# A transformer stack: three attentions, routed expert mixtures, recurrent memory, adapted linears

A Trainium2 kernel in raw Bass, and a series of changes to it. Each change is traced through the code, then its result is given.

The kernel runs `B` sequences one after another; each of the five engines has its own instruction stream with a loop over the sequences, and semaphores order the streams. In the causal attention the vector engine splits queries and keys into bf16 parts in `b_parts`, and DMAs issued by sync and gpsimd spread them over the rows of `b_qs` and `b_ks`, which gpsimd fills first. The tensor engine computes scores for the row maxima, then transposed scores with the negated maxima as extra rows, and the scalar engine takes the exponentials. The later mixed attention uses the columns of `FREG` and `V` again, and the phases share one arena carved anew for each. Sync clears most semaphores per sequence, the `a_`, `f_`, `b_` and `c_` ones after `front_done` reaches 4 and the rest after `sequence_ended` reaches 4.

## The inputs

The reference program's inputs, by name, type and shape:

~~~text
L0_attn_a_x: float32 [8, 512, 128]
L0_attn_a_proj: float32 [16, 8, 32]
L0_attn_a_w_qkv: float32 [384, 128]
L0_attn_a_w_out: float32 [128, 128]
L0_attn_a_b_out: float32 [128]
L0_attn_a_gamma: float32 [128]
L0_attn_a_beta: float32 [128]
L0_attn_a_w1: float32 [512, 128]
L0_attn_a_b1: float32 [512]
L0_attn_a_w2: float32 [128, 512]
L0_attn_a_b2: float32 [128]
L0_attn_b_qkv_w: float32 [384, 128]
L0_attn_b_qkv_b: float32 [384]
L0_attn_b_proj_w: float32 [128, 128]
L0_attn_b_proj_b: float32 [128]
L0_ffn_prototypes: float32 [32, 128]
L0_ffn_B: float32 [32, 16, 128]
L0_ffn_A: float32 [32, 128, 16]
L0_ffn_bias: float32 [32, 128]
L0_ffn_temp: float32 []
L1_attn_a_W_in: float32 [128, 416]
L1_attn_a_conv_k: float32 [4, 1, 160]
L1_attn_a_theta: float32 [1, 1, 32, 4, 8]
L1_attn_a_decay_slopes: float32 [28]
L1_attn_a_anchor_slopes: float32 [4]
L1_attn_a_score_scale: float32 [32]
L1_attn_a_W_re: float32 [4, 4]
L1_attn_a_W_im: float32 [4, 4]
L1_attn_a_norm_scale: float32 [8]
L1_attn_a_W_out: float32 [128, 128]
L1_attn_b_w_qkv: float32 [128, 3072]
L1_attn_b_w_o: float32 [1024, 128]
L1_attn_b_log_p: float32 [16, 1, 1]
L1_attn_b_log_a: float32 [16, 1, 1]
L1_attn_b_w1: float32 [32, 32]
L1_attn_b_b1: float32 [32]
L1_attn_b_w2: float32 [32, 16]
L1_attn_b_b2: float32 [16]
L1_ffn_W: float32 [128, 128]
L1_ffn_b: float32 [128]
L1_ffn_lora_down: float32 [4, 100]
L1_ffn_lora_up: float32 [50, 4]
L1_ffn_down_aux: float32 [100, 128]
L1_ffn_up_aux: float32 [128, 50]
~~~

## The kernel

This version passes the check below. Parts that the changes do not touch are left out, as marked.

~~~python
from contextlib import ExitStack
import numpy as np
import concourse.bass as bass
from concourse import mybir
F32 = mybir.dt.float32
BF16 = mybir.dt.bfloat16
U32 = mybir.dt.uint32
ALU = mybir.AluOpType
ACT = mybir.ActivationFunctionType
AX = mybir.AxisListType
P = 128
D = 128
T = 512
TT = T // P
EPS_LN = 1e-5
A_HEADS, A_F = 16, 32
A_HD = D // A_HEADS
A_FEATS = A_HEADS * A_F
A_HIDDEN = 4 * D
EPS_ATTN = 1e-8
N_EXPERT, RANK = 32, 16
B_HEADS = 16
B_HD = D // B_HEADS
QUARTER = P // 4
B_SCALE = float(1.0 / np.sqrt(B_HD))
C_K, C_KQ, C_ANCHOR, C_M, C_TAPS = 32, 4, 4, 8, 4
C_H = D // C_K
C_CHUNKS = C_K * C_H * C_M // P
MAGIC = 1.5 * 2.0 ** 23
TWO_PI = 6.283185
HALF_PI = 1.5707963
E_HEADS, E_HD = 16, 64
E_CH = 2 * E_HEADS
QROWS = P // E_HEADS
STEP = 32
TABLE = T + STEP
GROUPS = P // QROWS
E_SCALE = 1.0 / 8.0
MASKED = -1e30
TWO_BF16_ONES = float(np.array([0x3F803F80], np.uint32).view(np.float32)[0])
PARTS = {
# ... lines 42 to 55 left out
WIDTH = {g: sum(n for _, n in parts) for g, parts in PARTS.items()}
ROWS = [("ones", P), ("a_bo", D), ("a_b2", D), ("b_bv", D), ("b_bo", D), ("d_b", D)]
ROW_WIDTH = sum(n for _, n in ROWS)
SETUP_KERPLE, SETUP_DVE = 19, 24
E_PROJ = 5 * E_HEADS * E_HD
def build(nc, x, w_a, w_f, w_b, w_c, w_d, w_e, w_proj, rows, out, last=8):
    B = x.shape[0]
    weights_in = dict(a=w_a, f=w_f, b=w_b, c=w_c, d=w_d, e=w_e)
    ctx = ExitStack()
    with ctx:
        def sb(name, cols, dt=F32, parts=P):
            shape = [parts] + (list(cols) if type(cols) in (tuple, list) else [cols])
            return ctx.enter_context(nc.sbuf_tensor(name, shape, dt))
        def sem(name):
            return ctx.enter_context(nc.semaphore(name))
        W, weight_tiles = {}, {}
        ARENA = 4096 * 2 + 8192
# ... lines 73 to 98 left out
        X = sb("x", (TT, D))
        XN = sb("x_normed", (TT, D))
        XT = sb("x_normed_feature", T)
# ... lines 102 to 106 left out
        V = sb("e_values", (TT, E_HEADS, E_HD))
# ... lines 108 to 110 left out
        FREG = sb("mixed_scores", (GROUPS, T))
        proj = FREG[:, :, :].rearrange("p g j -> p (g j)")[:, 0:E_PROJ]
        def carve():
            at = [0]
            def take(*shape):
# ... lines 116 to 121 left out
                if len(shape) == 3:
                    v = v.rearrange("p (a b c) -> p a b c", a=shape[0], b=shape[1])
                return v
            return take
        x_in = V[:, :, :, :].rearrange("p t h d -> p (t h d)")[:, 0:TT * D].rearrange("p (t d) -> p t d", t=TT)
        t = carve()
        a_qT, a_kT, a_qf, a_kf = t(T), t(T), t(4, T), t(TT, A_FEATS)
        a_kvz = t(4, D + A_HEADS)
        a_token, a_z, a_attn = t(TT, D), t(TT, A_HEADS), t(T)
        a_r, a_hT, a_y = t(TT, D), t(4, T), t(TT, D)
        t = carve()
        f_xx, f_d, f_top, f_idx, f_idxf = t(TT), t(TT, N_EXPERT), t(TT, 8), t(TT, 8), t(TT, 8)
        f_w, f_gate, f_gateT, f_h, f_sq = t(8, TT), t(2 * TT, N_EXPERT), t(T), t(4, T), t(TT, D)
        f_near = t(TT, 2)
        t = carve()
        b_q, b_k, b_rest = t(T), t(T), t(T)
        b_parts = t(2 * 3, T // 2).bitcast(BF16)
        b_qs = FREG[:, :, :].rearrange("p g j -> p (g j)")[:, E_PROJ:E_PROJ + 8 * T // 2].rearrange("p (b t) -> p b t", b=8).bitcast(BF16)
        b_ks_flat = V[:, :, :, :].rearrange("p t h d -> p (t h d)")
        b_ks = b_ks_flat.rearrange("p (n t) -> p n t", n=16).bitcast(BF16)
        b_pT, b_rs, b_o, b_oT = t(8, T), t(16), t(TT, D), t(T)
        b_val = t(TT * B_HEADS, QUARTER).rearrange("p (t h) d -> p t h d", t=TT)
        b_of = t(T)
        b_negmax, b_maxrest = t(16), t(16)
        b_maxparts, b_maxT = t(24).bitcast(BF16), t(2, P // 2).bitcast(BF16)
        t = carve()
        c_z, c_conv, c_pw, c_inv, c_y = t(2, T + 4), t(2, T), t(T), t(T), t(T)
        c_rr, c_ff, c_re, c_im, c_pr, c_pi = t(2, T), t(2, T), t(2, T), t(2, T), t(2, T), t(2, T)
        c_nr, c_ni = t(2, T), t(2, T)
        c_qr, c_qi = t(2, T), t(2, T)
        t = carve()
        QT, KT, S = t(8, T), t(8, T), t(E_HEADS, T)
        REGIONS = [v.rearrange("p a b -> p (a b)") for v in (S, FREG)]
        e_hidden = sb("e_hidden", (2, 2, T))
        e_oT = tmp[:, 0:2, :].rearrange("p a b -> p (a b)")
        e_sum, e_rs = sb("e_row_sum", 16), sb("e_row_sum_inverse", 16)
        PS = ctx.enter_context(nc.psum_tensor("banks", [P, 8, 512], F32))
        rows_loaded = sem("rows_loaded")
        w_loaded = {g: sem(f"w_{g}_loaded") for g in PARTS}
        sequence_go = sem("sequence_go")
        x_loaded = sem("x_loaded")
        b_spread_pool = sem("b_spread_pool")
        out_stored = sem("out_stored")
        setup_act = sem("setup_act")
        setup_dve = sem("setup_dve")
        setup_pe = sem("setup_pe")
        setup_pool = sem("setup_pool")
        cleared = []
        def seq_sem(name):
            cleared.append(sem(name))
            return cleared[-1]
        sequence_ended = seq_sem("sequence_ended")
        dve_step = seq_sem("dve_step")
        act_step = seq_sem("act_step")
# ... lines 176 to 181 left out
        y_psum = seq_sem("y_psum")
        x_shifted = seq_sem("x_shifted")
        x_done = seq_sem("x_done")
        a_proj, a_qk, a_v = seq_sem("a_proj"), seq_sem("a_qk"), seq_sem("a_v")
        a_fpre, a_neg, a_exp, a_feat = seq_sem("a_fpre"), seq_sem("a_neg"), seq_sem("a_exp"), seq_sem("a_feat")
        a_kv, a_masked, a_att, a_attn_ready = seq_sem("a_kv"), seq_sem("a_masked"), seq_sem("a_att"), seq_sem("a_attn")
        a_normed, a_attn_T = seq_sem("a_normed"), seq_sem("a_attn_T")
        a_h, a_gelu = seq_sem("a_h"), seq_sem("a_gelu")
        f_xp, f_xxd, f_d2, f_dist = seq_sem("f_xp"), seq_sem("f_xxd"), seq_sem("f_d2"), seq_sem("f_dist")
        f_spread_up = seq_sem("f_spread_up")
        f_diff, f_e2, f_gated = seq_sem("f_diff"), seq_sem("f_e2"), seq_sem("f_gated")
        f_gT, f_gTs, f_hp, f_hs, f_gh = seq_sem("f_gT"), seq_sem("f_gTs"), seq_sem("f_hp"), seq_sem("f_hs"), seq_sem("f_gh")
        b_proj, b_vs = seq_sem("b_proj"), seq_sem("b_vs")
        b_split, b_ones, b_mparts, b_mT, b_mTs = (seq_sem(n) for n in ("b_split", "b_ones", "b_mparts", "b_mT", "b_mTs"))
        b_mrows = [seq_sem("b_mrows0"), seq_sem("b_mrows1")]
        b_st = seq_sem("b_st")
        b_spread = [seq_sem("b_spread_sync"), b_spread_pool]
        b_sc, b_max, b_exp = seq_sem("b_sc"), seq_sem("b_max"), seq_sem("b_exp")
        b_of_ready, b_oq = seq_sem("b_of_ready"), seq_sem("b_oq")
        b_pv, b_od, b_ot, b_ots = seq_sem("b_pv"), seq_sem("b_od"), seq_sem("b_ot"), seq_sem("b_ots")
        c_zp, c_zs, c_cv, c_lp, c_pws = seq_sem("c_zp"), seq_sem("c_zs"), seq_sem("c_cv"), seq_sem("c_lp"), seq_sem("c_pws")
        c_up, c_mag, c_frac, c_trig = seq_sem("c_up"), seq_sem("c_mag"), seq_sem("c_frac"), seq_sem("c_trig")
        c_pwx, c_ab, c_prod, c_sum = seq_sem("c_pwx"), seq_sem("c_ab"), seq_sem("c_prod"), seq_sem("c_sum")
        c_query, c_weighted = seq_sem("c_query"), seq_sem("c_weighted")
        c_qs, c_scan = seq_sem("c_qs"), seq_sem("c_scan")
        c_norm, c_silu = seq_sem("c_norm"), seq_sem("c_silu")
        e_w, e_qk, e_rope, e_add = seq_sem("e_w"), seq_sem("e_qk"), seq_sem("e_rope"), seq_sem("e_add")
        e_vp, e_vs, e_sc, e_evac = seq_sem("e_vp"), seq_sem("e_vs"), seq_sem("e_sc"), seq_sem("e_evac")
        e_dma = [seq_sem(f"e_dma{q}") for q in range(4)]
        e_zero = seq_sem("e_zero")
        e_m1, e_hadd, e_gelu, e_m2 = seq_sem("e_m1"), seq_sem("e_hadd"), seq_sem("e_gelu"), seq_sem("e_m2")
        e_fk, e_fin, e_nmx, e_exp = seq_sem("e_fk"), seq_sem("e_fin"), seq_sem("e_nmx"), seq_sem("e_exp")
        e_ptc_act = seq_sem("e_ptc_act")
        e_tp, e_ptc, e_pv, e_div = seq_sem("e_tp"), seq_sem("e_ptc"), seq_sem("e_pv"), seq_sem("e_div")
        e_ots, e_y, e_x = seq_sem("e_ots"), seq_sem("e_y"), seq_sem("e_x")
        front_done = seq_sem("front_done")
        cleared_early = [s for s in cleared if s.name[:2] in ("a_", "f_", "b_", "c_")]
        def y_tile(tt):
            return PS[:, 6 - 2 * (tt // 2), D * (tt % 2):D * (tt % 2 + 1)]
        def y_half(half):
            return PS[:, 6 - 2 * half, 0:2 * D].rearrange("p (t d) -> p t d", t=2)
        def width(ib, g):
            return P * ib + STEP * (g // 4 + 1)
        def table_at(ib, g):
            return T - 1 - (P * ib + QROWS * g)
        def score_bank(h):
            return (6, 7, 0, 1)[h % 4]
        def raw_scores(ib):
            return REGIONS[ib % 2].rearrange("p (h j) -> p h j", h=E_HEADS)
        def probs_T(ib):
            return REGIONS[ib % 2].rearrange("p (jb i h) -> p jb i h", jb=TT, h=E_HEADS)
        def mixed(ib, g, lo, hi):
            at = T * (4 * (3 - g // 4) + g % 4)
            return REGIONS[(ib + 1) % 2][:, at + lo:at + hi]
        Q_PARTS, K_PARTS = (0, 0, 1, 0, 2, 1), (0, 1, 0, 2, 0, 1)
        B_ROWS = len(Q_PARTS) * B_HD
        SPREAD = [(which, part, prod) for which, parts in enumerate((Q_PARTS, K_PARTS))
                  for part in range(3) for prod in range(6) if parts[prod] == part]
        POOL_SPREADS = 8
        def spread(eng, a, which, part, prod):
            at = 64 * a + B_HD * prod
            dst = (b_qs, b_ks[:, 8 * a:8 * a + 8, :])[which]
            return eng.dma_start(dst[at:at + B_HD, :, :], b_parts[64 * a:64 * a + 64, 3 * which + part, :])
        block = ctx.enter_context(nc.Block())
        @block.sync
        def _(sp):
            def load_x(b):
                sp.dma_start(x_in, x[bass.ds(b, 1)].rearrange("o (t p) d -> p (o t) d", p=P)).then_inc(x_loaded, 16)
            def sequence(b, load_next):
                sp.dma_start(proj, w_proj[:, :]).then_inc(e_w, 16)
                if last >= 3:
                    sp.wait_ge(b_ones, 1)
                    for n, (which, part, prod) in enumerate(SPREAD):
                        sp.wait_ge(b_split, 3 * which + part + 1)
                        spread(sp, 0, which, part, prod).then_inc(b_spread[0], 16)
                        if n >= POOL_SPREADS:
                            spread(sp, 1, which, part, prod).then_inc(b_spread[0], 16)
                    for ib in range(TT):
                        sp.wait_ge(b_mTs, ib + 1)
                        for a in range(2):
                            at = 64 * a + B_ROWS
                            sp.dma_start(b_qs[at:at + 3, :, P * ib:P * (ib + 1)],
                                         b_maxT[24 * a:24 * a + 24, ib % 2, :]).then_inc(b_mrows[ib % 2], 16)
                if last >= 7:
                    for ib in range(TT):
                        sp.wait_ge(e_evac, 16 * (ib + 1))
                        for g in range(GROUPS):
                            if g == 4 and ib == 0:
                                sp.wait_ge(e_vp, 8)
                            if g == 4 and ib:
                                sp.wait_ge(e_pv, 2 * ib)
                            n = width(ib, g)
                            sp.dma_start(mixed(ib, g, 0, n),
                                         raw_scores(ib)[QROWS * g:QROWS * (g + 1), :, 0:n]).then_inc(e_dma[g // 4], 16)
                if last >= 7:
                    sp.wait_ge(front_done, 4)
                    for s in cleared_early:
                        sp.sem_clear(s)
                    sp.wait_ge(e_pv, 2 * TT)
                    sp.wait_ge(e_w, 16)
                else:
                    sp.wait_ge(x_done, 1)
                if load_next:
                    load_x(b + 1)
                sp.wait_ge(x_done, 1)
                sp.dma_start(out[bass.ds(b, 1)].rearrange("o (t p) d -> p (o t) d", p=P), X[:, :, :]).then_inc(out_stored, 16)
                if last < 7:
                    sp.wait_ge(e_w, 16)
                sp.wait_ge(sequence_ended, 4)
                for s in cleared:
                    if last < 7 or s not in cleared_early:
# ... lines 293 to 295 left out
            load_x(0)
            sp.dma_start(row_tile[:, :], rows[:, :]).then_inc(rows_loaded, 16)
            for g in PARTS:
                sp.dma_start(weight_tiles[g][:, :], weights_in[g][:, :]).then_inc(w_loaded[g], 16)
            if B > 1:
                with sp.Fori(0, B - 1) as b:
                    sequence(b, True)
            sequence(B - 1, False)
            sp.wait_ge(out_stored, 16 * B + 1)
        @block.gpsimd
        def _(pool):
            def settle(ins):
                pool_count[0] += 1
                ins.then_inc(pool_step, 1)
                pool.wait_ge(pool_step, pool_count[0])
            pool_count = [0]
            nc.gpsimd.memset(half_pi, HALF_PI).then_inc(setup_pool, 1)
            nc.gpsimd.memset(one_col, 1.0).then_inc(setup_pool, 1)
            nc.gpsimd.memset(neg_half, -0.5).then_inc(setup_pool, 1)
            nc.gpsimd.memset(const[:, 6:7], 0.5).then_inc(setup_pool, 1)
            nc.gpsimd.memset(v_aug[:, :, D:D + 1], 1.0).then_inc(setup_pool, 1)
            pool.wait_ge(setup_pool, 5)
            def ln(k):
                pool.wait_ge(ln_var, k + 1)
                nc.gpsimd.tensor_tensor(rstd[:, :], varp[:, :], neg_half, ALU.pow).then_inc(ln_rstd, 1)
            def mixture(k, ln_no):
                ln(ln_no)
                pool.wait_ge(f_d2, k + 1)
                d = f_near.rearrange("p t e -> p (t e)")
                nc.gpsimd.tensor_tensor(d, d, const[:, 6:7].to_broadcast([P, TT * 2]), ALU.pow).then_inc(f_dist, 1)
            with pool.Fori(0, B) as b:
                pool_count[0] = 0
                for k in range(3):
                    ln(k)
                if last >= 2:
                    mixture(0, 3)
                pool.wait_ge(x_shifted, 1)
                settle(nc.gpsimd.memset(b_qs.rearrange("p b t -> p (b t)").bitcast(F32), 0.0))
                settle(nc.gpsimd.memset(b_ks_flat, 0.0))
                settle(nc.gpsimd.memset(b_ks_flat[32:64, 0:8 * T // 2], TWO_BF16_ONES))
                nc.gpsimd.memset(b_ks_flat[96:128, 8 * T // 2:], TWO_BF16_ONES).then_inc(b_ones, 1)
                pool.wait_ge(b_ones, 1)
                if last >= 3:
                    ln(4)
                    pool.wait_ge(tr_in, 4 * TT)
                    nc.gpsimd.memset(b_val[:, :, :, B_HD + 1:], 0.0)
                    nc.gpsimd.memset(b_val[:, :, :, B_HD:B_HD + 1], 1.0).then_inc(b_ones, 1)
                    for which, part, prod in SPREAD[:POOL_SPREADS]:
                        pool.wait_ge(b_split, 3 * which + part + 1)
                        spread(pool, 1, which, part, prod).then_inc(b_spread[1], 16)
                if last >= 4:
                    mixture(1, 5)
                if last >= 5:
                    ln(6)
                    for c in range(C_CHUNKS):
                        i, kq = c % 2, c // 2 % 2
                        pool.wait_ge(c_scan, 2 * c + 1)
                        pool.wait_ge(c_qs, 2 * (c // 2) + 1)
                        nc.gpsimd.tensor_tensor(c_pr[:, i, :], c_qr[:, kq, :], c_nr[:, i, :], ALU.mult).then_inc(c_weighted, 1)
                        pool.wait_ge(c_scan, 2 * c + 2)
                        pool.wait_ge(c_qs, 2 * (c // 2) + 2)
                        nc.gpsimd.tensor_tensor(c_pi[:, i, :], c_qi[:, kq, :], c_ni[:, i, :], ALU.mult).then_inc(c_weighted, 1)
                if last >= 6:
                    ln(7)
                if last >= 7:
                    pool.drain().then_inc(front_done, 1)
                    ln(8)
                    for n in range(16):
                        pool.wait_ge(e_rope, n + 1)
                        dst = QT if n % 2 == 0 else KT
                        pair = tmp[:, 2 * (n % 2):2 * (n % 2) + 2, :]
                        nc.gpsimd.tensor_tensor(dst[:, n // 2, :], pair[:, 0, :], pair[:, 1, :], ALU.add).then_inc(e_add, 1)
                    for ib in range(TT):
                        for g in range(GROUPS):
                            n = GROUPS * ib + g
                            w = width(ib, g)
                            if g % 4 == 0 and g < 12:
                                if g == 0 and ib:
                                    pool.wait_ge(e_dma[3], 64 * ib)
                                if g == 4 and ib == 0:
                                    pool.wait_ge(e_vp, 8)
                                if g == 4 and ib:
                                    pool.wait_ge(e_pv, 2 * ib)
                                for g4 in range(g, g + 4):
                                    ins = nc.gpsimd.memset(mixed(ib, g4, w, P * (ib + 1)), 0.0)
                                ins.then_inc(e_zero, 1)
                            pool.wait_ge(e_m1, n + 1)
                            f = mixed(ib, g, 0, w)
                            nc.gpsimd.tensor_tensor(f, f, e_bias_table[:, table_at(ib, g):table_at(ib, g) + w],
                                                    ALU.add).then_inc(e_fk, 1)
                if last >= 8:
                    ln(9)
                pool.drain().then_inc(sequence_ended, 1)
                pool.wait_ge(sequence_go, b + 1)
        @block.scalar
        def _(act):
            A = nc.scalar.activation
            act_count = [0]
            def settle(ins):
                act_count[0] += 1
                ins.then_inc(act_step, 1)
                act.wait_ge(act_step, act_count[0])
# ... lines 398 to 435 left out
            def mixture(k, tr):
                for tt in range(TT):
                    act.wait_ge(tr_in, TT * tr + tt + 1)
                    A(f_sq[:, tt, :], XN[:, tt, :], ACT.Square, accum_out=f_xx[:, tt:tt + 1]).then_inc(f_xxd, 1)
                feature_layout(tr)
                for c in range(4):
                    if c == 2:
                        act.wait_ge(f_diff, k + 1)
                        A(f_w[:, 1, :], f_w[:, 0, :], ACT.Exp, scale=f_negtinv[:, 0:1]).then_inc(f_e2, 1)
                    act.wait_ge(f_hp, 4 * k + c + 1)
                    A(f_h[:, c, :], PS[:, 2 + c, :], ACT.Copy).then_inc(f_hs, 1)
                act.wait_ge(f_gT, k + 1)
                A(f_gateT[0:N_EXPERT, :], PS[0:N_EXPERT, 1, :], ACT.Copy).then_inc(f_gTs, 1)
            def causal_attention():
                feature_layout(3)
                act.wait_ge(b_proj, 3)
                A(b_val[:, :, :, 0:B_HD], PS[:, 4, :].rearrange("p (t h d) -> p t h d", t=TT, h=B_HEADS),
                  ACT.Copy).then_inc(b_vs, 1)
                def maxima_rows(ib):
                    act.wait_ge(b_mT, ib + 1)
                    if ib >= 2:
                        act.wait_ge(b_mrows[ib % 2], 32)
                    A(b_maxT[0:48, ib % 2, :], PS[:, 3, :].bitcast(BF16)[0:48, 0:P], ACT.Copy).then_inc(b_mTs, 1)
                def outputs_to_sbuf(ib):
                    act.wait_ge(b_pv, 4 * (ib + 1))
                    if ib:
                        act.wait_ge(b_oq, ib)
                    A(b_of, PS[:, 6 + ib % 2, :], ACT.Copy).then_inc(b_of_ready, 1)
                maxima_rows(0)
                for n in range(64):
                    w = P * (n // 16 + 1)
                    if n % 16 == 8 and n // 16 + 1 < TT:
                        maxima_rows(n // 16 + 1)
                    if n % 16 == 3 and n > 16:
                        outputs_to_sbuf(n // 16 - 1)
                    act.wait_ge(b_st, n + 1)
                    if n >= 8 and n % 4 == 0:
                        act.wait_ge(b_pv, n // 4 - 1)
                    A(b_pT[:, n % 8, 0:w], PS[:, 4 + n % 2, 0:w], ACT.Exp, scale=B_SCALE).then_inc(b_exp, 1)
                outputs_to_sbuf(TT - 1)
                act.wait_ge(b_ot, 1)
                A(b_oT, PS[:, 4, :], ACT.Copy).then_inc(b_ots, 1)
# ... lines 478 to 510 left out
            def mixed_attention():
                feature_layout(7)
                def values_to_sbuf(r):
                    act.wait_ge(e_vp, r + 1)
                    A(V[:, r // 2, 8 * (r % 2):8 * (r % 2) + 8, 0:E_HD],
                      PS[:, 4 + r % 2, :].rearrange("p (h d) -> p h d", h=8), ACT.Copy).then_inc(e_vs, 1)
# ... lines 517 to 526 left out
                for ib in range(TT):
# ... lines 528 to 544 left out
                    for j in range(2):
                        act.wait_ge(e_pv, 2 * ib + j + 1)
                        A(e_oT[:, 512 * j:512 * (j + 1)], PS[:, 4 + j, :], ACT.Copy).then_inc(e_ots, 1)
            with act.Fori(0, B) as b:
# ... lines 549 to 568 left out
        def _(dve):
            V_ = nc.vector
            count = [0]
            def settle(ins):
                count[0] += 1
                ins.then_inc(dve_step, 1)
                dve.wait_ge(dve_step, count[0])
# ... lines 576 to 608 left out
            KERPLE_READY = done[0]
# ... lines 610 to 614 left out
            assert KERPLE_READY == SETUP_KERPLE and done[0] == SETUP_DVE
            def ln_stats(k, src, have_stats=False):
                if not have_stats:
                    for tt in range(TT):
# ... lines 619 to 623 left out
                V_.tensor_scalar(varp[:, :], mv[:, :, 1], EPS_LN, None, ALU.add).then_inc(ln_var, 1)
            def normalise(dst, src, done=None):
                for tt in range(TT):
                    ins = V_.tensor_scalar(dst[:, tt, :], src[:, tt, :], mv[:, tt, 0:1], rstd[:, tt:tt + 1],
# ... lines 628 to 631 left out
            def layer_norm(k, src=X, have_stats=True):
                ln_stats(k, src, have_stats)
                dve.wait_ge(ln_rstd, k + 1)
                normalise(XN, src, tr_in)
            def add_y(y_no, dst=X, src=X):
                for half in range(2):
                    tiles = slice(2 * half, 2 * half + 2)
# ... lines 639 to 642 left out
                settle(ins)
            def scaled_norm(k, dst, src, shift, done):
                for tt in range(TT):
                    ins = V_.scalar_tensor_tensor(src[:, tt, :], src[:, tt, :], mv[:, tt, 0:1], W["a_gamma"], ALU.subtract, ALU.mult)
                settle(ins)
                dve.wait_ge(ln_rstd, k + 1)
                for tt in range(TT):
                    V_.scalar_tensor_tensor(dst[:, tt, :], src[:, tt, :], rstd[:, tt:tt + 1], shift(tt), ALU.mult, ALU.add).then_inc(done, 1)
            def linear_attention(b):
                layer_norm(0, x_in, have_stats=False)
# ... lines 653 to 686 left out
                dve.wait_ge(out_stored, b * 16 + 1)
                V_.tensor_tensor(X[:, :, :], x_in, W["a_beta"].unsqueeze(1).to_broadcast([P, TT, D]), ALU.add).then_inc(x_shifted, 1)
                add_y(2, a_y, a_r)
                ln_stats(2, a_y, have_stats=True)
                dve.wait_ge(x_shifted, 1)
                scaled_norm(2, X, a_y, lambda tt: X[:, tt, :], x_shifted)
                dve.wait_ge(x_shifted, TT + 1)
            def mixture(k, ln_no, y_no):
                layer_norm(ln_no, have_stats=ln_no > 3)
                dve.wait_ge(f_xp, k + 1)
                dve.wait_ge(f_xxd, 4 * (k + 1))
                for tt in range(TT):
                    ins = V_.tensor_scalar(f_d[:, tt, :], f_p2[:, :], f_xx[:, tt:tt + 1], None, ALU.add)
                settle(ins)
                settle(V_.scalar_tensor_tensor(f_d, PS[:, 0, 0:TT * N_EXPERT].rearrange("p (t e) -> p t e", t=TT), 2.0,
                                               f_d, ALU.mult, ALU.subtract))
                settle(V_.tensor_scalar(f_d, f_d, 0.0, None, ALU.min))
                for tt in range(TT):
                    ins = V_.max(f_top[:, tt, :], f_d[:, tt, :])
                settle(ins)
                V_.tensor_scalar(f_near, f_top[:, :, 0:2], -1.0, None, ALU.mult).then_inc(f_d2, 1)
                idx = f_idx.bitcast(U32)
                for tt in range(TT):
                    ins = V_.max_index(idx[:, tt, :], f_top[:, tt, :], f_d[:, tt, :])
                settle(ins)
                settle(V_.tensor_copy(f_idxf, idx))
                dve.wait_ge(f_dist, k + 1)
                V_.tensor_tensor(f_w[:, 0, :], f_near[:, :, 1], f_near[:, :, 0], ALU.subtract).then_inc(f_diff, 1)
                dve.wait_ge(f_e2, k + 1)
                settle(V_.tensor_scalar(f_w[:, 2, :], f_w[:, 1, :], 1.0, None, ALU.add))
                settle(V_.reciprocal(f_w[:, 2, :], f_w[:, 2, :]))
                settle(V_.tensor_tensor(f_w[:, 3, :], f_w[:, 1, :], f_w[:, 2, :], ALU.mult))
                for tt in range(TT):
                    for j in range(2):
                        ins = V_.tensor_scalar(f_gate[:, TT * j + tt, :], W["expert_no"], f_idxf[:, tt, j:j + 1],
                                               f_w[:, 2 + j, tt:tt + 1], ALU.is_equal, ALU.mult)
                settle(ins)
                V_.tensor_tensor(f_gate[:, 0:TT, :], f_gate[:, 0:TT, :], f_gate[:, TT:, :], ALU.add).then_inc(f_gated, 1)
                dve.wait_ge(f_hs, 4 * (k + 1))
                for c in range(4):
                    dve.wait_ge(f_spread_up, 4 * k + c + 1)
                    V_.tensor_tensor(f_h[:, c, :], PS[:, 2 + c, :], f_h[:, c, :], ALU.mult).then_inc(f_gh, 1)
                add_y(y_no)
            def causal_attention():
                layer_norm(4)
                for j, dst in enumerate((b_q, b_k)):
                    dve.wait_ge(b_proj, j + 1)
                    bias = W["b_bias"]
                    V_.scalar_tensor_tensor(tmp[:, 0, :], PS[:, 2 * j, :], bias[:, 2 * j:2 * j + 1], W["b_cos"], ALU.add, ALU.mult)
                    settle(V_.scalar_tensor_tensor(tmp[:, 1, :], PS[:, 2 * j + 1, :], bias[:, 2 * j + 1:2 * j + 2],
                                                   W["b_sin"], ALU.add, ALU.mult))
                    settle(V_.tensor_tensor(dst, tmp[:, 0, :], tmp[:, 1, :], ALU.add))
                    V_.tensor_copy(b_parts[:, 3 * j, :], dst).then_inc(b_split, 1)
                    dve.wait_ge(b_split, 3 * j + 1)
                    settle(V_.tensor_tensor(b_rest, dst, b_parts[:, 3 * j, :], ALU.subtract))
                    V_.tensor_copy(b_parts[:, 3 * j + 1, :], b_rest).then_inc(b_split, 1)
                    dve.wait_ge(b_split, 3 * j + 2)
                    V_.tensor_tensor(b_parts[:, 3 * j + 2, :], b_rest, b_parts[:, 3 * j + 1, :], ALU.subtract).then_inc(b_split, 1)
                def row_max(ib, h):
                    n = 16 * ib + h
                    dve.wait_ge(b_sc, n + 1)
                    V_.tensor_reduce(mx[:, h:h + 1], PS[:, n % 3, 0:P * (ib + 1)], AX.X, ALU.max).then_inc(b_max, 1)
                def max_parts(ib):
                    dve.wait_ge(b_max, 16 * (ib + 1))
                    if ib:
                        dve.wait_ge(b_mT, ib)
                    settle(V_.tensor_scalar(b_negmax, mx[:, 0:16], -1.0, None, ALU.mult))
                    neg, rest = (v.rearrange("p (b a) -> p a b", a=2) for v in (b_negmax, b_maxrest))
                    parts = b_maxparts.rearrange("p (a s b) -> p a s b", a=2, s=3)
                    settle(V_.tensor_copy(parts[:, :, 0, :], neg))
                    settle(V_.tensor_tensor(rest, neg, parts[:, :, 0, :], ALU.subtract))
                    settle(V_.tensor_copy(parts[:, :, 1, :], rest))
                    V_.tensor_tensor(parts[:, :, 2, :], rest, parts[:, :, 1, :], ALU.subtract).then_inc(b_mparts, 1)
                def normalised(ib):
                    dve.wait_ge(b_oq, ib + 1)
                    if ib:
                        dve.wait_ge(b_od, ib)
                    o = PS[:, 6 + ib % 2, :].rearrange("p (h d) -> p h d", h=B_HEADS)
                    settle(V_.reciprocal(b_rs, o[:, :, B_HD]))
                    V_.tensor_tensor(b_o[:, ib, :].rearrange("p (h d) -> p h d", h=B_HEADS), o[:, :, 0:B_HD],
                                     b_rs.unsqueeze(2).to_broadcast([P, B_HEADS, B_HD]), ALU.mult).then_inc(b_od, 1)
                for ib in range(2):
                    for h in range(16):
                        row_max(ib, h)
                    max_parts(ib)
                for ib in range(TT):
                    if ib + 2 < TT:
                        for h in range(16):
                            row_max(ib + 2, h)
                            if h == 8 and ib:
                                normalised(ib - 1)
                        max_parts(ib + 2)
                    elif ib:
                        normalised(ib - 1)
                normalised(TT - 1)
                add_y(4)
# ... lines 783 to 827 left out
            def mixed_attention():
# ... lines 829 to 836 left out
                for ib in range(TT):
# ... lines 838 to 863 left out
                    first = 4 * sum(range(1, ib + 1))
                    def divide(gq):
                        for g in range(4 * gq, 4 * gq + 4, 2):
                            dve.wait_ge(e_exp, GROUPS * ib + g + 2)
# ... lines 868 to 909 left out
        def _(pe):
# ... lines 911 to 927 left out
            def feature_layout(k, src):
                for tt in range(TT):
                    pe.wait_ge(tr_in, TT * k + tt + 1)
                    nc.tensor.transpose(PS[:, 7 - 2 * (tt // 2), P * tt:P * (tt + 1)], src[:, tt, :], ident).then_inc(tr_psum, 1)
            def tok(t, tt):
                return t[:, P * tt:P * (tt + 1)]
            def linear_attention():
# ... lines 935 to 942 left out
                for n in range(8):
                    c = n % 4
                    pe.wait_ge(a_qk, 1 if n < 4 else 2)
                    if n >= 3:
                        pe.wait_ge(a_feat, n - 2)
# ... lines 948 to 994 left out
            def mixture(k, tr):
                feature_layout(tr, XN)
                pe.wait_ge(xT_ready, 2 * (tr + 1))
                for tt in range(TT):
                    d = PS[:, 0, N_EXPERT * tt:N_EXPERT * (tt + 1)]
                    ins = mm(d, tok(XT, tt), W["f_proto"], start=True, stop=True)
                ins.then_inc(f_xp, 1)
                for c in range(4):
                    mm(PS[:, 2 + c, :], W["f_down"][:, P * c:P * (c + 1)], XT[:, :], start=True, stop=True).then_inc(f_hp, 1)
                pe.wait_ge(f_gated, k + 1)
                for tt in range(TT):
                    ins = nc.tensor.transpose(PS[0:N_EXPERT, 1, P * tt:P * (tt + 1)], f_gate[:, tt, :], ident)
                ins.then_inc(f_gT, 1)
                pe.wait_ge(f_gTs, k + 1)
                pe.wait_ge(f_hs, 4 * (k + 1))
                gT = f_gateT[0:N_EXPERT, :]
                for c in range(4):
                    mm(PS[:, 2 + c, :], W["f_spread"][0:N_EXPERT, P * c:P * (c + 1)], gT, start=True, stop=True).then_inc(f_spread_up, 1)
                pe.wait_ge(f_gh, 4 * (k + 1))
                up = W["f_up"].rearrange("p (c d) -> p c d", c=4)
                for tt in range(TT):
                    y = y_tile(tt)
                    for c in range(4):
                        mm(y, tok(f_h[:, c, :], tt), up[:, c, :], start=c == 0, stop=False)
                    ins = mm(y, gT[:, P * tt:P * (tt + 1)], W["f_bias"][0:N_EXPERT, :], start=False, stop=True)
                    if tt % 2:
                        ins.then_inc(y_psum, 1)
            def causal_attention(b):
                feature_layout(3, XN)
                pe.wait_ge(xT_ready, 8)
                for j, name in enumerate(("b_q", "b_qrot", "b_k", "b_krot")):
                    ins = mm(PS[:, j, :], W[name], XT[:, :], start=True, stop=True)
                    if j % 2 == 1:
                        ins.then_inc(b_proj, 1)
                for tt in range(TT):
                    v = PS[:, 4, D * tt:D * (tt + 1)]
                    mm(v, tok(XT, tt), W["b_v"], start=True, stop=False)
                    ins = mm(v, R["ones"], R["b_bv"], start=False, stop=True)
                ins.then_inc(b_proj, 1)
                def scores(ib, h):
                    n, blk = 16 * ib + h, h // 2
                    if n >= 3:
                        pe.wait_ge(b_max, n - 2)
                    mm(PS[:, n % 3, 0:P * (ib + 1)], b_qs[:, blk, P * ib:P * (ib + 1)],
                       b_ks[:, 8 * (h % 2) + blk, 0:P * (ib + 1)], start=True, stop=False)
                    mm(PS[:, n % 3, P * ib:P * (ib + 1)], ident_bf, causal_mask, start=False, stop=True).then_inc(b_sc, 1)
                def maxima_T(ib):
                    pe.wait_ge(b_mparts, ib + 1)
                    if ib:
                        pe.wait_ge(b_mTs, ib)
                    nc.tensor.transpose(PS[:, 3, :].bitcast(BF16)[0:48, 0:P], b_maxparts, ident_bf).then_inc(b_mT, 1)
                def scores_T(n):
                    ib, h = n // 16, n % 16
                    blk = h // 2
                    if n >= 2:
                        pe.wait_ge(b_exp, n - 1)
                    for jb in range(ib + 1):
                        ins = mm(PS[:, 4 + n % 2, P * jb:P * (jb + 1)], b_ks[:, 8 * (h % 2) + blk, P * jb:P * (jb + 1)],
                                 b_qs[:, blk, P * ib:P * (ib + 1)], start=True, stop=jb < ib)
                    mm(PS[:, 4 + n % 2, P * ib:P * (ib + 1)], ident_bf, causal_mask_T, start=False, stop=True).then_inc(b_st, 1)
                def times_v(quad):
                    ib, g = quad // 4, quad % 4
                    pe.wait_ge(b_exp, 4 * quad + 4)
                    if g == 0 and ib >= 2:
                        pe.wait_ge(b_od, ib - 1)
                    for jb in range(ib + 1):
                        for k in range(4):
                            ins = mm(PS[QUARTER * k:QUARTER * (k + 1), 6 + ib % 2, P * g:P * (g + 1)],
                                     b_val[:, jb, 4 * g + k, :], b_pT[:, 4 * (quad % 2) + k, P * jb:P * (jb + 1)],
                                     start=jb == 0, stop=jb == ib)
                    ins.then_inc(b_pv, 1)
                def outputs_T(ib):
                    pe.wait_ge(b_of_ready, ib + 1)
                    for g in range(4):
                        ins = nc.tensor.transpose(PS[:, 6 + ib % 2, P * g:P * (g + 1)], b_of[:, P * g:P * (g + 1)], ident)
                    ins.then_inc(b_oq, 1)
                pe.wait_ge(b_vs, 1)
                pe.wait_ge(b_ones, 2)
                pe.wait_ge(b_spread[0], (24 - POOL_SPREADS) * 16)
                pe.wait_ge(b_spread[1], b * (POOL_SPREADS * 16) + POOL_SPREADS * 16)
                for h in range(16):
                    scores(0, h)
                for h in range(16):
                    scores(1, h)
                    if h == 3:
                        maxima_T(0)
                for n in range(64):
                    ib, h = n // 16, n % 16
                    if h == 0:
                        pe.wait_ge(b_mrows[ib % 2], 32 * (ib // 2 + 1))
                    scores_T(n)
                    if n % 4 == 1 and n > 4:
                        times_v(n // 4 - 1)
                    if ib + 2 < TT:
# ... lines 1089 to 1141 left out
            def gather(c):
                pe.wait_ge(c_weighted, 2 * c + 2)
                w = W["c_gather"][:, P * c:P * (c + 1)]
                mm(PS[:, 6, :], w, c_pr[:, c % 2, :], start=c == 0, stop=False)
                mm(PS[:, 6, :], w, c_pi[:, c % 2, :], start=False, stop=c == C_CHUNKS - 1).then_inc(c_sum, 1)
            def adapted_linear(tr):
                feature_layout(tr, XN)
# ... lines 1149 to 1155 left out
            def mixed_attention():
# ... lines 1157 to 1167 left out
                def values(r):
                    if r >= 2:
                        pe.wait_ge(e_vs, r - 1)
                    mm(PS[:, 4 + r % 2, :], tok(XT, r // 2), proj[:, 4 * n_ch + 512 * (r % 2):4 * n_ch + 512 * (r % 2 + 1)],
                       start=True, stop=True).then_inc(e_vp, 1)
                values(0)
                values(1)
                pe.wait_ge(e_rope, 16)
                pe.wait_ge(e_add, 16)
                def scores(ib):
                    w = P * (ib + 1)
                    for h in range(E_HEADS):
                        n = 16 * ib + h
                        if n >= 4 and h % 2 == 0:
                            pe.wait_ge(e_evac, n - 2)
                        at = 64 * (h % 2)
                        mm(PS[:, score_bank(h), 0:w], QT[at:at + 64, h // 2, P * ib:P * (ib + 1)], KT[at:at + 64, h // 2, 0:w],
                           start=True, stop=True).then_inc(e_sc, 1)
# ... lines 1186 to 1189 left out
                for ib in range(TT):
# ... lines 1191 to 1217 left out
                    for k in range(4 * (ib + 1)):
# ... lines 1219 to 1221 left out
                        for g4 in range(4):
                            if jb == 0:
                                pe.wait_ge(e_div, GROUPS * ib + 4 * gq + g4 + 1)
                            ins = nc.tensor.transpose(PS[:, 2 + k % 4, P * g4:P * (g4 + 1)],
                                                      mixed(ib, 4 * gq + g4, P * jb, P * (jb + 1)), ident)
# ... lines 1227 to 1231 left out
                    for c in range(8):
# ... lines 1233 to 1236 left out
                        if c % 4 == 3:
                            ins.then_inc(e_pv, 1)
                    if ib + 1 < TT:
                        pe.wait_ge(e_evac, 16 * (ib + 1) + 14)
                    for c in range(8):
                        pe.wait_ge(e_ots, 2 * ib + c // 4 + 1)
                        ins = mm(PS[:, 7, 0:D], e_oT[:, P * c:P * (c + 1)], W["e_out"][:, D * c:D * (c + 1)],
                                 start=c == 0, stop=c == 7)
                    ins.then_inc(e_y, 1)
            with pe.Fori(0, B) as b:
                linear_attention()
                if last >= 2:
                    mixture(0, 2)
                if last >= 3:
                    causal_attention(b)
                if last >= 4:
                    mixture(1, 4)
                if last >= 5:
                    phase_memory()
                if last >= 6:
                    adapted_linear(6)
                if last >= 7:
                    pe.drain().then_inc(front_done, 1)
                    mixed_attention()
                if last >= 8:
                    adapted_linear(8)
                pe.drain().then_inc(sequence_ended, 1)
# ... lines 1264 to 1272 left out
def _layout(i):
# ... lines 1274 to 1298 left out
    def rope(hd, n):
# ... lines 1300 to 1302 left out
        return (np.tile(np.concatenate([cos, cos]), (n, 1)).astype(f4), np.tile(np.concatenate([-sin, sin]), (n, 1)).astype(f4))
# ... lines 1304 to 1365 left out
ORDER = ["w_a", "w_f", "w_b", "w_c", "w_d", "w_e", "w_proj", "rows"]
LAST = 8
def kernel(**inputs):
# ... lines 1369 to 1373 left out
    args = [nc.dram_tensor(n + "_dram", arrays[n].shape, mybir.dt.from_np(arrays[n].dtype), kind="ExternalInput").ap()
            for n in ["x"] + ORDER]
    out = nc.dram_tensor("out_dram", x.shape, F32, kind="ExternalOutput").ap()
# ... lines 1377 to 1380 left out
~~~

## The check

Each version is built for the chip and then run in the instruction-level simulator with its race detector on. The run must end, and the outputs must be finite and agree with the reference within bounds. A version can fail by a data race (a PSUM bank conflict among them), a semaphore race, a deadlock, NaN or inf, wrong values, a read of memory that it has not written, or a refusal by the build. The simulator fills memory that was never written with NaN and refuses most reads of bytes that still belong to an earlier tile.

## Change 1, to the kernel above

~~~diff
--- before.py
+++ after.py
@@ -250,7 +250,7 @@
             def sequence(b, load_next):
                 sp.dma_start(proj, w_proj[:, :]).then_inc(e_w, 16)
                 if last >= 3:
-                    sp.wait_ge(b_ones, 1)
+                    sp.wait_ge(b_ones, 2)
                     for n, (which, part, prod) in enumerate(SPREAD):
                         sp.wait_ge(b_split, 3 * which + part + 1)
                         spread(sp, 0, which, part, prod).then_inc(b_spread[0], 16)
~~~

The sync engine now waits for `b_ones` to reach 2 instead of 1 before it issues its first spread DMA. Two things are to be checked: whether the second increment of `b_ones` on gpsimd is reached without anything that the waiting sync stream has yet to issue, and whether that wait still orders all fills of `b_qs` and `b_ks` before the spread writes.

`b_ones` gets two increments per sequence, both on gpsimd: one on the last fill of `b_ks_flat`, one on the second memset of `b_val`. Between them gpsimd waits for `b_ones` 1, for `ln_var` 5 inside `ln(4)`, and for `tr_in` 16. Sync's next wait is `b_split` 1. The vector engine gives that only after `b_proj` 1, and the tensor engine gives `b_proj` only after `feature_layout(3, XN)`, whose last wait is `tr_in` 4 * 3 + 3 + 1 = 16. `layer_norm(4)` itself waits for the `ln_rstd` of `ln(4)`. Sync's first spread therefore depended on these already, and the raised count adds only two memsets. The second increment needs no spread.

Three fills end in `settle`, which waits on `pool_step`. The fourth carries the first increment, and `pool.wait_ge(b_ones, 1)` stands before the `b_val` memsets. A count of 2 therefore includes all four fills, among them the ones in rows 32 to 63 whose rows 32 to 47 the spreads with `prod` 4 and 5 overwrite.

Verdict: it passes the check.

Result: the version passed the check.

## Change 2, on top of change 1

~~~diff
--- before.py
+++ after.py
@@ -136,9 +136,7 @@
         t = carve()
         b_q, b_k, b_rest = t(T), t(T), t(T)
         b_parts = t(2 * 3, T // 2).bitcast(BF16)
-        b_qs = FREG[:, :, :].rearrange("p g j -> p (g j)")[:, E_PROJ:E_PROJ + 8 * T // 2].rearrange("p (b t) -> p b t", b=8).bitcast(BF16)
-        b_ks_flat = V[:, :, :, :].rearrange("p t h d -> p (t h d)")
-        b_ks = b_ks_flat.rearrange("p (n t) -> p n t", n=16).bitcast(BF16)
+        b_qs, b_ks = t(8, T // 2).bitcast(BF16), t(8, T // 2).bitcast(BF16)
         b_pT, b_rs, b_o, b_oT = t(8, T), t(16), t(TT, D), t(T)
         b_val = t(TT * B_HEADS, QUARTER).rearrange("p (t h) d -> p t h d", t=TT)
         b_of = t(T)
@@ -160,7 +158,6 @@
         w_loaded = {g: sem(f"w_{g}_loaded") for g in PARTS}
         sequence_go = sem("sequence_go")
         x_loaded = sem("x_loaded")
-        b_spread_pool = sem("b_spread_pool")
         out_stored = sem("out_stored")
         setup_act = sem("setup_act")
         setup_dve = sem("setup_dve")
@@ -195,7 +192,7 @@
         b_split, b_ones, b_mparts, b_mT, b_mTs = (seq_sem(n) for n in ("b_split", "b_ones", "b_mparts", "b_mT", "b_mTs"))
         b_mrows = [seq_sem("b_mrows0"), seq_sem("b_mrows1")]
         b_st = seq_sem("b_st")
-        b_spread = [seq_sem("b_spread_sync"), b_spread_pool]
+        b_spread = [seq_sem("b_spread_sync"), seq_sem("b_spread_pool")]
         b_sc, b_max, b_exp = seq_sem("b_sc"), seq_sem("b_max"), seq_sem("b_exp")
         b_of_ready, b_oq = seq_sem("b_of_ready"), seq_sem("b_oq")
         b_pv, b_od, b_ot, b_ots = seq_sem("b_pv"), seq_sem("b_od"), seq_sem("b_ot"), seq_sem("b_ots")
@@ -240,7 +237,7 @@
         POOL_SPREADS = 8
         def spread(eng, a, which, part, prod):
             at = 64 * a + B_HD * prod
-            dst = (b_qs, b_ks[:, 8 * a:8 * a + 8, :])[which]
+            dst = (b_qs, b_ks)[which]
             return eng.dma_start(dst[at:at + B_HD, :, :], b_parts[64 * a:64 * a + 64, 3 * which + part, :])
         block = ctx.enter_context(nc.Block())
         @block.sync
@@ -329,17 +326,16 @@
                     ln(k)
                 if last >= 2:
                     mixture(0, 3)
-                pool.wait_ge(x_shifted, 1)
-                settle(nc.gpsimd.memset(b_qs.rearrange("p b t -> p (b t)").bitcast(F32), 0.0))
-                settle(nc.gpsimd.memset(b_ks_flat, 0.0))
-                settle(nc.gpsimd.memset(b_ks_flat[32:64, 0:8 * T // 2], TWO_BF16_ONES))
-                nc.gpsimd.memset(b_ks_flat[96:128, 8 * T // 2:], TWO_BF16_ONES).then_inc(b_ones, 1)
-                pool.wait_ge(b_ones, 1)
                 if last >= 3:
                     ln(4)
                     pool.wait_ge(tr_in, 4 * TT)
                     nc.gpsimd.memset(b_val[:, :, :, B_HD + 1:], 0.0)
                     nc.gpsimd.memset(b_val[:, :, :, B_HD:B_HD + 1], 1.0).then_inc(b_ones, 1)
+                    pool.wait_ge(b_ones, 1)
+                    pairs = b_ks.rearrange("p b t -> p (b t)").bitcast(F32)
+                    nc.gpsimd.memset(pairs[32:64, :], TWO_BF16_ONES)
+                    nc.gpsimd.memset(pairs[96:128, :], TWO_BF16_ONES).then_inc(b_ones, 1)
+                    pool.wait_ge(b_ones, 2)
                     for which, part, prod in SPREAD[:POOL_SPREADS]:
                         pool.wait_ge(b_split, 3 * which + part + 1)
                         spread(pool, 1, which, part, prod).then_inc(b_spread[1], 16)
@@ -1019,7 +1015,7 @@
                     ins = mm(y, gT[:, P * tt:P * (tt + 1)], W["f_bias"][0:N_EXPERT, :], start=False, stop=True)
                     if tt % 2:
                         ins.then_inc(y_psum, 1)
-            def causal_attention(b):
+            def causal_attention():
                 feature_layout(3, XN)
                 pe.wait_ge(xT_ready, 8)
                 for j, name in enumerate(("b_q", "b_qrot", "b_k", "b_krot")):
@@ -1032,11 +1028,11 @@
                     ins = mm(v, R["ones"], R["b_bv"], start=False, stop=True)
                 ins.then_inc(b_proj, 1)
                 def scores(ib, h):
-                    n, blk = 16 * ib + h, h // 2
+                    n, at, blk = 16 * ib + h, 64 * (h % 2), h // 2
                     if n >= 3:
                         pe.wait_ge(b_max, n - 2)
-                    mm(PS[:, n % 3, 0:P * (ib + 1)], b_qs[:, blk, P * ib:P * (ib + 1)],
-                       b_ks[:, 8 * (h % 2) + blk, 0:P * (ib + 1)], start=True, stop=False)
+                    mm(PS[:, n % 3, 0:P * (ib + 1)], b_qs[at:at + B_ROWS, blk, P * ib:P * (ib + 1)],
+                       b_ks[at:at + B_ROWS, blk, 0:P * (ib + 1)], start=True, stop=False)
                     mm(PS[:, n % 3, P * ib:P * (ib + 1)], ident_bf, causal_mask, start=False, stop=True).then_inc(b_sc, 1)
                 def maxima_T(ib):
                     pe.wait_ge(b_mparts, ib + 1)
@@ -1045,12 +1041,13 @@
                     nc.tensor.transpose(PS[:, 3, :].bitcast(BF16)[0:48, 0:P], b_maxparts, ident_bf).then_inc(b_mT, 1)
                 def scores_T(n):
                     ib, h = n // 16, n % 16
-                    blk = h // 2
+                    at, blk = 64 * (h % 2), h // 2
+                    rows = slice(at, at + B_ROWS + 3)
                     if n >= 2:
                         pe.wait_ge(b_exp, n - 1)
                     for jb in range(ib + 1):
-                        ins = mm(PS[:, 4 + n % 2, P * jb:P * (jb + 1)], b_ks[:, 8 * (h % 2) + blk, P * jb:P * (jb + 1)],
-                                 b_qs[:, blk, P * ib:P * (ib + 1)], start=True, stop=jb < ib)
+                        ins = mm(PS[:, 4 + n % 2, P * jb:P * (jb + 1)], b_ks[rows, blk, P * jb:P * (jb + 1)],
+                                 b_qs[rows, blk, P * ib:P * (ib + 1)], start=True, stop=jb < ib)
                     mm(PS[:, 4 + n % 2, P * ib:P * (ib + 1)], ident_bf, causal_mask_T, start=False, stop=True).then_inc(b_st, 1)
                 def times_v(quad):
                     ib, g = quad // 4, quad % 4
@@ -1069,9 +1066,8 @@
                         ins = nc.tensor.transpose(PS[:, 6 + ib % 2, P * g:P * (g + 1)], b_of[:, P * g:P * (g + 1)], ident)
                     ins.then_inc(b_oq, 1)
                 pe.wait_ge(b_vs, 1)
-                pe.wait_ge(b_ones, 2)
                 pe.wait_ge(b_spread[0], (24 - POOL_SPREADS) * 16)
-                pe.wait_ge(b_spread[1], b * (POOL_SPREADS * 16) + POOL_SPREADS * 16)
+                pe.wait_ge(b_spread[1], POOL_SPREADS * 16)
                 for h in range(16):
                     scores(0, h)
                 for h in range(16):
@@ -1248,7 +1244,7 @@
                 if last >= 2:
                     mixture(0, 2)
                 if last >= 3:
-                    causal_attention(b)
+                    causal_attention()
                 if last >= 4:
                     mixture(1, 4)
                 if last >= 5:
~~~

`b_qs` and `b_ks` move into carved storage without zero fills, `scores` and `scores_T` contract over row ranges, and `b_spread_pool` becomes a cleared semaphore. Two things are to be checked: whether every row of `b_qs` and `b_ks` that is read was written in storage free of live data, and whether each clear of `b_spread_pool` follows all its increments and waits.

The arrays carved for this phase now take 15048 columns; `ARENA` is 16384. Spreads write rows 0 to 47 and 64 to 111, which are the `B_ROWS` = 48 rows that `scores` reads per head. `scores_T` reads three more: in `b_qs` the `b_maxT` rows, awaited through `b_mrows`, and in `b_ks` the ones from the memsets of `pairs`. Those memsets follow `pool.wait_ge(tr_in, 4 * TT)`, and both engines' spreads follow `b_ones` 2. Every row read is written.

`b_spread_pool` is now in `cleared`, and its prefix puts it in `cleared_early`. In the first sequence gpsimd queues 8 DMAs, worth 128; the tensor engine waits for 128, all drain, and sync clears the semaphore after `front_done` 4. These DMAs come from the software DGE, which keeps a running count of what it queued on the semaphore, and `sp.sem_clear(s)` does not reset that count.

In the second sequence eight more bring the semaphore to 128 and the count to 256. The tensor engine's wait passes, but `pool.drain().then_inc(front_done, 1)` waits for 256. On the chip too, Pool would stay there.

Verdict: it fails with a semaphore race.

Result: the version failed with a semaphore race.

~~~text
SemaphoreRace: Pool (I-646) drains, which waits for semaphore $165 b_spread_pool to reach 256, the software DGE's count for the DMAs it queued on it, but the semaphore is at 128 after being decremented or cleared without a dma_reset: on hardware Pool is still waiting (dma_reset the semaphore before clearing it).
~~~

## Change 3, to the kernel above

~~~diff
--- before.py
+++ after.py
@@ -226,6 +226,8 @@
             return T - 1 - (P * ib + QROWS * g)
         def score_bank(h):
             return (6, 7, 0, 1)[h % 4]
+        def dve_copies(ib):
+            return 2 * (ib + 1) + (ib + 2) // 2
         def raw_scores(ib):
             return REGIONS[ib % 2].rearrange("p (h j) -> p h j", h=E_HEADS)
         def probs_T(ib):
@@ -237,7 +239,8 @@
         B_ROWS = len(Q_PARTS) * B_HD
         SPREAD = [(which, part, prod) for which, parts in enumerate((Q_PARTS, K_PARTS))
                   for part in range(3) for prod in range(6) if parts[prod] == part]
-        POOL_SPREADS = 8
+        MAX_AHEAD = 28
+        POOL_SPREADS = 10
         def spread(eng, a, which, part, prod):
             at = 64 * a + B_HD * prod
             dst = (b_qs, b_ks[:, 8 * a:8 * a + 8, :])[which]
~~~

`POOL_SPREADS` goes from 8 to 10, and the helper `dve_copies` and the constant `MAX_AHEAD` are added. Two things are to be checked: whether sync and gpsimd together issue every spread once, with `b_spread` counts matching the waits on the tensor engine in every sequence, and whether the `b_split` values that gpsimd now waits for are reached without its later work.

`SPREAD` has 12 entries, six per value of `which`. Sync issues all 12 for half 0 and, under `n >= POOL_SPREADS`, entries 10 and 11 for half 1: 14 DMAs, 224 counts. gpsimd issues `SPREAD[:POOL_SPREADS]` for half 1: 10 DMAs, 160 counts. The tensor engine waits for (24 - 10) * 16 = 224 on `b_spread[0]`, which is cleared every sequence, and for `b * 160 + 160` on `b_spread[1]`, which comes from `sem` and is never cleared. Each of the 24 spreads is issued once, and each wait equals everything issued so far, so the DMA page of the Trainium skill makes it proof that all the data landed.

The entries that move to gpsimd are (1, 0, 4) and (1, 1, 1), which wait for `b_split` 4 and 5. The vector engine makes six increments in its `j` loop; outside its own counts that loop waits only for `b_proj` 1 and 2, and `layer_norm(4)` before it needs `ln(4)`, which gpsimd has already issued. `mixture(1, 5)` comes later in both streams. Entry (1, 0, 4) writes rows 96 to 103 over the ones, after `pool.wait_ge(b_ones, 1)`. The diff adds no use of `dve_copies` or `MAX_AHEAD`.

Verdict: it passes the check.

Result: the version passed the check.
